# A change to a kernel

A Trainium2 kernel in raw Bass. Each change is traced through the code before it is run; then its result is given, and at the end why.

## The inputs

From the reference program:

~~~python
kernel_name = 'mk_vit_tower_d1_tok_img768_r4_f95233'
~~~

The reference program's inputs, by name, type and shape:

~~~text
x: float32 [64, 3, 96, 96]
L0_tok_proj_w: float32 [192, 768]
L0_tok_proj_b: float32 [192]
L0_tok_cls_token: float32 [1, 1, 192]
L0_tok_pos_embedding: float32 [1, 37, 192]
L0_attn_W_lin: float32 [576, 192]
L0_attn_b_lin: float32 [576]
L0_attn_conv_w: float32 [576, 1, 3]
L0_attn_conv_b: float32 [576]
L0_attn_W_out: float32 [192, 192]
L0_attn_b_out: float32 [192]
L0_attn_h_param: float32 [2, 192, 512]
L0_attn_win_b: float32 [1, 192, 1]
L0_attn_alphas: float32 [1, 192, 1]
L0_attn_Bmat: float32 [2, 1, 192, 1]
L0_ffn_weights_in: float32 [21, 192]
L0_ffn_weights_out: float32 [21, 192]
~~~

## The kernel

This version passes the check below. Parts that the changes do not touch are left out, as marked.

~~~python
from contextlib import ExitStack
import numpy as np
import concourse.bass as bass
from concourse import mybir
F32 = mybir.dt.float32
ALU = mybir.AluOpType
ACT = mybir.ActivationFunctionType
AX_X = mybir.AxisListType.X
IMAGES = 64
CHANNELS_IN, SIDE, PATCH = 3, 96, 16
PATCHES = (SIDE // PATCH) ** 2
SEQ = PATCHES + 1
HALF_ROWS = 126
ROWS = HALF_ROWS + 1
PAIR_IMAGES = 2 * HALF_ROWS // PATCHES
TILES = -(-IMAGES * PATCHES // HALF_ROWS)
TAIL_ROWS = IMAGES * PATCHES - (TILES - 1) * HALF_ROWS
D = 192
KDIM = CHANNELS_IN * PATCH * PATCH
KCH = KDIM // 128
GROUPS = 3
DG = D // GROUPS
ORDERS = 2
ZC = (ORDERS + 1) * D
ZCH = [(c, min(128, ZC - c)) for c in range(0, ZC, 128)]
EPS = 1e-5
MAXLEN = 512
NODES = 21
TREE = 31
BATCH = 4
USLOTS = 3 * BATCH
STEPS = [list(range(t, min(t + BATCH, TILES))) for t in range(0, TILES, BATCH)]
WIDE = 1 + BATCH * HALF_ROWS
SPARE_STEPS = [3]
GSEQ = GROUPS * SEQ
PITCH = 2 * SEQ
def run_words(channels):
    return (channels - 1) * PITCH + SEQ
BLK = 8
NBLK = DG // BLK
LATE = 3
HALVES = [sum(STEPS[:LATE], []), sum(STEPS[LATE:], [])]
def build(nc, xT, wproj, posb, wlinA, wlinB, convw, woutA, woutB, filt, fpar, lags, ident, wffi, wffo, out):
    ctx = ExitStack()
    with ctx:
        def sb(name, shape):
            return ctx.enter_context(nc.sbuf_tensor(name, shape, F32))
        def sem(name):
            return ctx.enter_context(nc.semaphore(name))
        bank = [ctx.enter_context(nc.psum_tensor(f"bank{i}", [128, 512], F32)) for i in range(8)]
        ident_sb = sb("ident_sb", [128, 128])
# ... lines 52 to 60 left out
        wffo_sb = sb("wffo_sb", [128, D])
# ... lines 62 to 75 left out
        ROW = (ORDERS + 1) * D
# ... lines 77 to 87 left out
        scratch = nc.dram_tensor("filter_rows", [ORDERS, D, PITCH], F32, kind="Internal").ap()
        tokens = nc.dram_tensor("token_rows", [IMAGES * PATCHES + 1, ROW], F32, kind="Internal").ap()
        toep_sb = [sb(f"toep{i}_sb", [128, DG * GSEQ]) for i in range(ORDERS)]
        toep = [m[0:GSEQ, :].rearrange("p (a b) -> p a b", b=GSEQ) for m in toep_sb]
        HALF_DG = DG // 2
        late_image = IMAGES - -(-run_words(HALF_DG) // (ORDERS * DG))
        strip1_sb = sb("strip1_sb", [GSEQ, run_words(HALF_DG)])
        STRIPS = [(0, 0, DG, toep_sb[1][0:GSEQ, 0:run_words(DG)]),
# ... lines 96 to 98 left out
        AHEAD = DG * GSEQ // (KCH * ROWS)
        def images(t):
            if t < BATCH:
                return xbuf[:, t, :]
            if t < BATCH + AHEAD:
                return toep_sb[0][:, (t - BATCH) * KCH * ROWS:(t - BATCH + 1) * KCH * ROWS]
            return xbuf[:, (t - AHEAD) % BATCH, :]
        def images_free(queue, t):
            if t >= BATCH + AHEAD:
                before = t - AHEAD - BATCH if t < AHEAD + 2 * BATCH else t - BATCH
                queue.wait_ge(tok_ready, before + 1)
        zflat = zc[:, 0].rearrange("p a b -> p (a b)")
        ytmp = [zflat[0:GSEQ, k * 512:(k + 1) * 512].rearrange("p (b d) -> p b d", d=BLK) for k in range(2)]
# ... lines 112 to 117 left out
        used = [0]
        def part(n):
            used[0] += n
            return tflat[:, used[0] - n:used[0]]
        act_ = [part(len(ts) * NODES).rearrange("p (t n) -> p t n", n=NODES) for ts in HALVES]
        sgn = [part(len(ts) * 15).rearrange("p (t n) -> p t n", n=15) for ts in HALVES]
        reach = [part(len(ts) * (TREE + 1)).rearrange("p (t n) -> p t n", n=TREE + 1) for ts in HALVES]
        coef = [part(len(ts) * (TREE + 1)).rearrange("p (t n) -> p t n", n=TREE + 1) for ts in HALVES]
        q = [part(len(ts) * 8).rearrange("p (t n) -> p t n", n=8) for ts in HALVES]
        last = [part(len(ts) * 6).rearrange("p (t n) -> p t n", n=6) for ts in HALVES]
        sums = [part(len(ts) * 2).rearrange("p (t n) -> p t n", n=2) for ts in HALVES]
        coefT = sb("coefT", [128, 2, BATCH * ROWS])
        warm = coefT[:, :, :].rearrange("p a b -> p (a b)")
        WARM_START, WARM_MOVE = 2, 4
# ... lines 132 to 182 left out
        h2_ready = sem("h2_ready")
# ... lines 184 to 187 left out
        n2_ready = sem("n2_ready")
        n2T_ready = sem("n2T_ready")
        n2T_copied = sem("n2T_copied")
        logit_ready = sem("logit_ready")
        gelu_ready = sem("gelu_ready")
        tree = sem("tree")
        coef_ready = sem("coef_ready")
        cT_ready = sem("cT_ready")
        cT_copied = sem("cT_copied")
        ffn_ready = sem("ffn_ready")
        f_copied = sem("f_copied")
        out_early = sem("out_early")
        out_ready = sem("out_ready")
        stored = sem("stored")
        BACK = {1: [0], 2: [1], 3: [2, 3]}
        BLOCKS_AT = {(1, 1): [0], (2, 0): [1], (2, 1): [2], (3, 0): [3, 4], (3, 1): [5, 6], (4, 0): [7, 8]}
        LAST = len(STEPS) - 1
        def back(g, c):
            return [STEPS[g][k] for k in BACK.get(c, []) if 0 <= g and k < len(STEPS[g])]
        def at(g, k):
            return STEPS[g][k:k + 1] if 0 <= g < len(STEPS) and k >= 0 else []
        def pairs_of(g):
            return list(range(STEPS[g][0] // 2, STEPS[g][-1] // 2 + 1))
        def order(g, k):
            return (k + 3) % len(ZCH) if g == LAST else k
        def columns(g):
            n = min(BATCH * HALF_ROWS, IMAGES * PATCHES - g * BATCH * HALF_ROWS)
            return slice(0 if g == 0 else 1, 1 + n), n // PATCHES
        def turned_in(g, c):
            return pairs_of(g)[c - 2:c - 1] if g < len(STEPS) and c >= 2 else []
        def turned_behind(t):
            p = (t - BATCH - 3) // BATCH * 2 + (t - BATCH - 3) % BATCH
            return [p] if t >= BATCH + 3 and (t - BATCH - 3) % BATCH < 2 else []
        def logits_behind(t):
            return [t // BATCH - 2] if t >= 2 * BATCH and t % BATCH == 1 else []
        PAIRS = [ts[k:k + 2] for ts in STEPS for k in range(0, len(ts), 2)]
        V_FIRST = STEPS[-1][:2], STEPS[-1][2:]
        TURNS = [list(range(s + a, min(s + b, IMAGES), 2))
                 for s in range(0, IMAGES, 2 * PAIR_IMAGES) for a, b in ((0, 8), (8, 14)) if s + a < IMAGES]
        def staged(t):
            return (spare if t // BATCH in SPARE_STEPS else stage)[0:ROWS, t % BATCH:]
        def gates(t):
            return staged(t)[:, 0, D:].rearrange("p (g a d) -> p g a d", g=GROUPS, a=ORDERS)
        def slot_free(queue, t):
            step = t // BATCH
            if step == SPARE_STEPS[0]:
                queue.wait_ge(tok_ready, TILES)
            elif step:
                p = (t - BATCH * (2 if step > SPARE_STEPS[0] else 1)) // 2
                queue.wait_ge(written[p], 16 * (2 if p == 0 else 1))
        def strips(queue, n):
            i, first, channels, dst = STRIPS[n]
            queue.wait_ge(filt_saved, 16 * 2)
            n_words = run_words(channels)
            for g in range(GROUPS):
                src = bass.AP(scratch.tensor, (i * D + g * DG + first) * PITCH, [[1, SEQ - 1], [1, n_words]])
                queue.dma_start(dst[g * SEQ:(g + 1) * SEQ - 1, :], src).then_inc(toep_in[n], 16)
            src = bass.AP(scratch.tensor, (i * D + first) * PITCH + SEQ - 1, [[DG * PITCH, GROUPS], [1, n_words]])
            queue.dma_start(dst[SEQ - 1:GSEQ:SEQ, :], src).then_inc(toep_in[n], 16)
        EARLY = LATE * BATCH // 2
        f_sb = [toep_sb[1][0:ROWS, k * 2 * D:(k + 1) * 2 * D] for k in range(EARLY)]
        def f_rows(p):
            return h[:, 2 * p:min(2 * p + 2, TILES)].rearrange("p t d -> p (t d)")
        def added(queue, p):
            if p < EARLY:
                queue.wait_ge(out_early, p + 1)
            else:
                queue.wait_ge(out_ready, p - EARLY + 1)
        DVE_SCALES = STEPS[-1][0]
        POOL_PAIR = DVE_SCALES // 2 - 1
        def to_memory(queue, t, n, rows, first, last, signal):
            dst = bass.AP(tokens.tensor, t * HALF_ROWS * ROW + first, [[ROW, rows], [HALF_ROWS * ROW, n], [1, last - first]])
            queue.dma_start(dst, staged(t)[1:1 + rows, 0:n, first:last]).then_inc(signal, 16)
        def v_back(queue, image, n, signal):
            for g in range(GROUPS):
                src = bass.AP(tokens.tensor, image * PATCHES * ROW + g * DG, [[ROW, PATCHES], [PATCHES * ROW, n], [1, DG]])
                queue.dma_start(V3[g * SEQ + 1:(g + 1) * SEQ, image:image + n], src).then_inc(signal, 16)
        def gates_back(queue, image, n, signal):
            w = ORDERS * DG
            for g in range(GROUPS):
                src = bass.AP(tokens.tensor, image * PATCHES * ROW + D + g * w, [[ROW, PATCHES], [PATCHES * ROW, n], [1, w]])
                queue.dma_start(G3[g * SEQ + 1:(g + 1) * SEQ, image:image + n].rearrange("p b a d -> p b (a d)"),
                                src).then_inc(signal, 16)
        def write_rows(queue, p):
            queue.wait_ge(gate_ready, 2 * p + 2)
            queue.wait_ge(vtok_ready, 2 * p + 2)
            to_memory(queue, 2 * p, 2, HALF_ROWS, 0, ROW, written[p])
            if p == 0:
                dst = bass.AP(tokens.tensor, IMAGES * PATCHES * ROW, [[ROW, 1], [1, ROW]])
                queue.dma_start(dst, staged(0)[0:1, 0]).then_inc(written[0], 16)
        def read_rows(queue, p, v_signal, g_signal):
            queue.wait_ge(written[p], 16 * (2 if p == 0 else 1))
            if PAIR_IMAGES * (p + 1) > late_image:
                queue.wait_ge(toep_made, 2 * GROUPS)
            v_back(queue, PAIR_IMAGES * p, PAIR_IMAGES, v_signal)
            gates_back(queue, PAIR_IMAGES * p, PAIR_IMAGES, g_signal)
        def position_zero(queue, v_signal, g_signal):
            queue.wait_ge(toep_made, 2 * GROUPS)
            w, at0 = ORDERS * DG, IMAGES * PATCHES * ROW
            for g in range(GROUPS):
                src = bass.AP(tokens.tensor, at0 + g * DG, [[ROW, 1], [0, IMAGES], [1, DG]])
                queue.dma_start(V3[g * SEQ:g * SEQ + 1], src).then_inc(v_signal, 16)
                src = bass.AP(tokens.tensor, at0 + D + g * w, [[ROW, 1], [0, IMAGES], [1, w]])
                queue.dma_start(G3[g * SEQ:g * SEQ + 1].rearrange("p b a d -> p b (a d)"), src).then_inc(g_signal, 16)
        def f_bank(p):
            return bank[(3, 0, 1, 4)[p % 4]]
        def cT_bank(g):
            return bank[5 if g % 2 else 7]
        THREE = len(ZCH) * (len(STEPS) - 2)
        def z_bank(n):
            return bank[4 + n % 2] if n < THREE else bank[(0, 5, 4)[(n - THREE) % 3]]
        def v_bank(t):
            return bank[1 if t % 2 else 7]
        def xs_bank(t):
            return bank[3 if t % 2 else 6]
        def tok_bank(t):
            return bank[t % 2 if t < 2 * BATCH else 0]
        def y_block(n):
            return bank[[0, 1, 4, 5][n % 4]][0:GSEQ, :].rearrange("p (b d) -> p b d", d=BLK)
        block = ctx.enter_context(nc.Block())
        @block.sync
        def _(sp):
            sp.dma_start(wproj_sb[:, 0:KCH // 2, :], wproj[:, 0:KCH // 2]).then_inc(w_first[0], 16)
            def load(t):
                sp.dma_start(images(t), xT[t]).then_inc(x_in[t], 16)
            load(0)
            sp.dma_start(wproj_sb[:, KCH // 2:, :], wproj[:, KCH // 2:]).then_inc(w_first[1], 16)
            sp.dma_start(posb_sb, posb).then_inc(w_pos, 16)
            for t in STEPS[0][1:]:
                load(t)
            for dst, src in ((ident_sb[:, :], ident), (wlinA_sb[:, :], wlinA), (wlinB_sb[:, :], wlinB),
                             (convw_sb[:, :, :], convw)):
                sp.dma_start(dst, src).then_inc(w_rest, 16)
            for t in range(BATCH, BATCH + AHEAD):
                load(t)
            for dst, src in ((woutA_sb[:, :], woutA), (woutB_sb[:, :], woutB),
                             (wffi_sb[:, :, :], wffi), (wffo_sb[:, :], wffo)):
                sp.dma_start(dst, src).then_inc(w_late, 16)
            sp.wait_ge(filt_step, 9)
            rows = scratch.rearrange("i r l -> r i l")
            sp.dma_start(rows[0:128], filt_sb[:, 0]).then_inc(filt_saved, 16)
            sp.dma_start(rows[128:D], filt_sb[0:64, 1]).then_inc(filt_saved, 16)
            for n in range(len(STRIPS)):
                strips(sp, n)
            for p in range(POOL_PAIR):
                write_rows(sp, p)
                if p:
                    read_rows(sp, p - 1, moved_v, moved_g)
            read_rows(sp, POOL_PAIR - 1, moved_v, moved_g)
            position_zero(sp, moved_v, moved_g)
            sp.wait_ge(vtok_ready, TILES)
            to_memory(sp, DVE_SCALES, 2, HALF_ROWS, 0, D, written_v)
            to_memory(sp, TILES - 1, 1, TAIL_ROWS, 0, D, written_v)
            sp.wait_ge(written_v, 16 * 2)
            image = DVE_SCALES // 2 * PAIR_IMAGES
            v_back(sp, image, IMAGES - image, tail_v)
            for p in range(len(PAIRS)):
                added(sp, p)
                ts = slice(2 * p, min(2 * p + 2, TILES))
                sp.dma_start(out[1:, ts, :], h[1:, ts, :]).then_inc(stored, 16)
                if p == 0:
                    zero = h[0:1, 0]
                    sp.dma_start(out[0:IMAGES, TILES, :],
                                 bass.AP(zero.tensor, zero.offset, [list(zero.ap[0]), [0, IMAGES], [1, D]])).then_inc(stored, 16)
            sp.wait_ge(stored, 16 * (len(PAIRS) + 1))
        @block.gpsimd
        def _(pool):
            for dst, src in ((filt_sb[:, :, :, :], filt), (fpar_sb[:, :, :], fpar), (lags_sb[:, :], lags)):
                pool.dma_start(dst, src).then_inc(w_filt, 16)
            nc.gpsimd.memset(neghalf[:, :], -0.5).then_inc(const_ready, 1)
            nc.gpsimd.memset(zc[:, :, :, :], 0.0).then_inc(const_ready, 1)
            nc.gpsimd.memset(ones_sb[:, :], 1.0).then_inc(const_ready, 1)
            def rsqrt(g, mv_sem, ve_sem, out_sem):
                ts = STEPS[g]
                pool.wait_ge(mv_sem, ts[-1] + 1)
                nc.gpsimd.tensor_scalar(vareps[:, 0:len(ts)], mv[:, ts[0]:ts[-1] + 1, 1], EPS, None,
                                        ALU.add).then_inc(ve_sem, 1)
                pool.wait_ge(ve_sem, g + 1)
                nc.gpsimd.tensor_tensor(rstd[:, ts[0]:ts[-1] + 1], vareps[:, 0:len(ts)], neghalf[:, 0:len(ts)],
                                        ALU.pow).then_inc(out_sem, 1)
            pool.wait_ge(const_ready, 3)
            rsqrt(0, mv_ready, ve_ready, rstd_ready)
            rsqrt(1, mv_ready, ve_ready, rstd_ready)
            rsqrt(2, mv_ready, ve_ready, rstd_ready)
            def softmax_scale(t):
                pool.wait_ge(exp_ready, 2 * t + 2)
                pool.wait_ge(rsum_ready, t + 1)
                for i in range(ORDERS):
                    s = gates(t)[:, :, i, :]
                    ins = nc.gpsimd.tensor_scalar(s, s, rsum[:, t, i:i + 1], None, ALU.mult)
                ins.then_inc(gate_ready, 1)
            for g in range(len(STEPS)):
                if STEPS[g][0] < DVE_SCALES:
                    for t in STEPS[g]:
                        if g + 3 < len(STEPS) and t == STEPS[g][len(STEPS[g + 3]) - 1]:
                            rsqrt(g + 3, mv_ready, ve_ready, rstd_ready)
                        softmax_scale(t)
            write_rows(pool, POOL_PAIR)
            read_rows(pool, POOL_PAIR, pool_v, pool_g)
            for g in range(len(STEPS)):
                rsqrt(g, mv2_ready, ve2_ready, rstd2_ready)
            for p in range(EARLY):
                pool.wait_ge(f_copied, p + 1)
                nc.gpsimd.tensor_tensor(f_rows(p), f_rows(p), f_sb[p], ALU.add).then_inc(out_early, 1)
        @block.scalar
        def _(act):
            def evac_T(src, pair, ready, copied, dstA, dstB):
                act.wait_ge(ready, pair + 1)
                half, k, n = 2 * pair // BATCH % 2, 2 * pair % BATCH, len(PAIRS[pair]) * HALF_ROWS
                lo = 1 if k else 0
                dst = slice(k * HALF_ROWS + lo, k * HALF_ROWS + 1 + n)
                nc.scalar.copy(dstA[:, half, dst], src[0:128, lo:1 + n]).then_inc(copied, 1)
                nc.scalar.copy(dstB[0:64, half, dst], src[0:64, 256 + lo:257 + n]).then_inc(copied, 1)
            act.wait_ge(w_filt, 16 * 3)
            for c in range(2):
                nc.scalar.activation(env[:, c], lags_sb[:, 0:SEQ], ACT.Exp, scale=fpar_sb[:, c, 0:1]).then_inc(env_exp, 1)
            act.wait_ge(w_rest, 16 * 4)
            act.wait_ge(const_ready, 3)
            def last_tap(g, c):
                n = len(ZCH) * g + c
                ch, (cols, _) = order(g, c), columns(g)
                m = ZCH[ch][1]
                act.wait_ge(z_ready, n + 1)
                if g >= 2 and c == 0:
                    act.wait_ge(v_ready, STEPS[g - 1][0])
                nc.scalar.activation(zc[0:m, g % 2, ch, cols], z_bank(n)[0:m, cols], ACT.Identity,
                                     bias=convw_sb[0:m, ch, 3:4], scale=convw_sb[0:m, ch, 2:3]).then_inc(tap2_ready, 1)
# ... lines 415 to 425 left out
            def exponentials(t):
                act.wait_ge(max_ready, t + 1)
                slot_free(act, t)
                for i in range(ORDERS):
                    nc.scalar.activation(
                        gates(t)[:, :, i, :],
                        xs_bank(t)[0:ROWS, i * D:(i + 1) * D].rearrange("p (g d) -> p g d", g=GROUPS),
                        ACT.Exp, bias=nmax[:, t, i:i + 1], accum_out=esum[:, t, i:i + 1]).then_inc(exp_ready, 1)
            def u_evac(p):
                evac_T(bank[2], p, uT_ready, uT_copied, uTA, uTB)
            def load(t):
                images_free(act, t)
                act.dma_start(images(t), xT[t]).then_inc(x_in[t], 16)
# ... lines 439 to 458 left out
            act.wait_ge(written_g, 16 * 2)
            act.wait_ge(toep_made, 2 * GROUPS)
            image = DVE_SCALES // 2 * PAIR_IMAGES
            gates_back(act, image, IMAGES - image, tail_g)
            def vT_evac(k):
                act.wait_ge(vT_ready, k + 1)
                s = k // 2
                if s >= 2 and k % 2 == 0:
                    act.wait_ge(o_ready, BATCH * (s - 1))
                A, B = vTA[s % 2], vTB[s % 2]
                n, first = len(TURNS[k]), 1 + k % 2 * 8 * PATCHES
                for side in range(2):
                    src = bank[k % 2][side * 64:side * 64 + 64, 0:n * GSEQ].rearrange("p (j g l) -> p g j l", g=GROUPS, l=SEQ)
                    for g, dst in enumerate((A[0:64], A[64:128], B[0:64])):
                        to = dst[:, first:first + 2 * n * PATCHES].rearrange("p (j s l) -> p s j l", s=2, l=PATCHES)[:, side]
                        nc.scalar.copy(to, src[:, g, :, 1:]).then_inc(vT_copied, 1)
                        if k == 0 and side == 0:
                            nc.scalar.copy(dst[:, 0:1], src[:, g, 0, 0:1]).then_inc(vT_copied, 1)
            def n2_evac(p):
                evac_T(bank[2], p, n2T_ready, n2T_copied, n2TA, n2TB)
            def gelu(k):
                act.wait_ge(logit_ready, k + 1)
                n = len(HALVES[k])
                logits = bank[3 if k == 0 else 6][0:ROWS, 0:n * NODES].rearrange("p (t n) -> p t n", n=NODES)
                nc.scalar.activation(act_[k], logits, ACT.Gelu).then_inc(gelu_ready, 1)
            def c_evac(g):
                act.wait_ge(cT_ready, g + 1)
                if g >= 2:
                    act.wait_ge(ffn_ready, 2 * (g - 1))
                n = len(STEPS[g]) * ROWS
                nc.scalar.copy(coefT[0:NODES, g % 2, 0:n], cT_bank(g)[0:NODES, 0:n]).then_inc(cT_copied, 1)
            vT_evac(0)
            for t in range(TILES):
                if t % 2 == 0 and t // 2 + 1 < len(TURNS):
                    vT_evac(t // 2 + 1)
                for p in turned_behind(t):
                    n2_evac(p)
                if LATE - 1 in logits_behind(t):
                    gelu(0)
            for p in range(sum(len(turned_behind(t)) for t in range(TILES)), len(PAIRS)):
                n2_evac(p)
            gelu(1)
            c_evac(0)
            for g in range(LATE):
                if g + 1 < LATE:
                    c_evac(g + 1)
                for p in pairs_of(g):
                    act.wait_ge(ffn_ready, p + 1)
                    nc.scalar.copy(f_sb[p], f_bank(p)[0:ROWS, 0:2 * D]).then_inc(f_copied, 1)
            for g in range(LATE, len(STEPS)):
                c_evac(g)
        @block.vector
        def _(dve):
            def tt(o, a, b, op):
                return nc.vector.tensor_tensor(o, a, b, op)
            nc.vector.memset(warm, 0.0).then_inc(warm_ready, 1)
            nc.vector.memset(uTB[64:128, :, :], 0.0).then_inc(ones_ready, 1)
            dve.wait_ge(ones_ready, 1)
            nc.vector.memset(uTB[64:65, :, :], 1.0).then_inc(ones_ready, 1)
            dve.wait_ge(w_pos, 16)
            tt(pos_sb[:, :, :], posb_sb[0:ROWS, :, 0], posb_sb[0:ROWS, :, 1], ALU.add).then_inc(pos_ready, 1)
            dve.wait_ge(pos_ready, 1)
            def moments(t, h_sem, st_sem, mv_sem):
                dve.wait_ge(h_sem, t + 1)
                nc.vector.bn_stats(stats[:, t % 2], h[:, t]).then_inc(st_sem, 1)
                dve.wait_ge(st_sem, t + 1)
                nc.vector.bn_aggr(mv[:, t], stats[:, t % 2]).then_inc(mv_sem, 1)
            def embed(t):
                dve.wait_ge(tok_ready, t + 1)
                tt(h[:, t], tok_bank(t)[0:ROWS, 0:D], pos_sb[:, t % 2], ALU.add).then_inc(h_ready, 1)
                moments(t, h_ready, st_ready, mv_ready)
            def normalise(ts, rstd_sem, out_sem):
                for t in ts:
                    dve.wait_ge(rstd_sem, t // BATCH + 1)
                    nc.vector.tensor_scalar(u[:, t % USLOTS], h[:, t], mv[:, t, 0:1], rstd[:, t:t + 1],
                                            ALU.subtract, ALU.mult).then_inc(out_sem, 1)
# ... lines 535 to 551 left out
            def maxima(t):
                dve.wait_ge(xs_ready, t + 1)
                nc.vector.tensor_reduce(nmax[:, t, :], xs_bank(t)[0:ROWS, 0:2 * D].rearrange("p (a d) -> p a d", a=2),
                                        AX_X, ALU.max, negate=True).then_inc(max_ready, 1)
            def v_tokens(t):
                dve.wait_ge(v_ready, t + 1)
                slot_free(dve, t)
                tt(staged(t)[:, 0, 0:D], v_bank(t)[0:ROWS, 0:D], u[:, t % USLOTS], ALU.add).then_inc(vtok_ready, 1)
            def inverse_sums(t):
                dve.wait_ge(exp_ready, 2 * t + 2)
                nc.vector.reciprocal(rsum[:, t, :], esum[:, t, :]).then_inc(rsum_ready, 1)
            f = filt_sb[:, :, :, 0:SEQ]
            done = [0]
            def step(*made):
                for ins in made:
                    ins.then_inc(filt_step, 1)
                    done[0] += 1
                dve.wait_ge(filt_step, done[0])
# ... lines 570 to 580 left out
            def filters_normed():
                dve.wait_ge(norm_all, 1)
                sums_ = bank[3][0:128, 0:ORDERS * SEQ].rearrange("p (i l) -> p i l", i=ORDERS)
                step(nc.vector.reciprocal(rnorm[:, :, 0:SEQ], sums_))
                step(*(tt(f[:, c], f[:, c], rnorm[:, :, 0:SEQ], ALU.mult) for c in range(2)))
                step(*(tt(f[:, c, :, SEQ - 1:SEQ], f[:, c, :, SEQ - 1:SEQ], fpar_sb[:, c, 2:4].unsqueeze(2), ALU.add) for c in range(2)))
# ... lines 587 to 633 left out
            for i in range(ORDERS):
                for k in range(NBLK):
# ... lines 636 to 638 left out
                    y = y_block(n)
                    tt(ytmp[n % 2], y, gate, ALU.mult).then_inc(gated, 1)
                    dve.wait_ge(gated, n + 1)
                    tt(v, v, ytmp[n % 2], ALU.add).then_inc(v_added, 1)
                    n += 1
            def residual(ts):
                for t in ts:
                    dve.wait_ge(o_ready, t + 1)
                    tt(h[:, t], bank[4 + t % 2][0:ROWS, 0:D], h[:, t], ALU.add).then_inc(h2_ready, 1)
                    moments(t, h2_ready, st2_ready, mv2_ready)
            steps = [0]
            FIRST_WALK = LATE * BATCH + BATCH + 2
            def link(ins):
                ins.then_inc(tree, 1)
                steps[0] += 1
                dve.wait_ge(tree, steps[0])
            def walk(k, part):
                ts = HALVES[k]
                a, s, r, c, qq = act_[k], sgn[k], reach[k], coef[k], q[k]
                nl = NODES - 1
                if part == 0:
                    dve.wait_ge(gelu_ready, k + 1)
                    logits = bank[3 if k == 0 else 6][0:ROWS, 0:len(ts) * NODES].rearrange("p (t n) -> p t n", n=NODES)
                    link(nc.vector.tensor_scalar(s, logits[:, :, 0:15], 0.0, None, ALU.is_gt))
                    nc.vector.tensor_copy(r[:, :, 2:3], s[:, :, 0:1])
                    nc.vector.tensor_scalar(r[:, :, 1:2], s[:, :, 0:1], -1.0, 1.0, ALU.mult, ALU.add)
                    link(tt(c[:, :, 2:3], a[:, :, 0:1], s[:, :, 0:1], ALU.mult))
                    link(tt(c[:, :, 1:2], a[:, :, 0:1], c[:, :, 2:3], ALU.subtract))
                elif part < 4:
                    lo, hi = 2 ** part - 1, 2 ** (part + 1) - 1
                    w = hi - lo
                    right = slice(2 * lo + 2, 2 * hi + 1, 2)
                    left = slice(2 * lo + 1, 2 * hi, 2)
                    tt(r[:, :, right], r[:, :, lo:hi], s[:, :, lo:hi], ALU.mult)
                    link(tt(qq[:, :, 0:w], r[:, :, lo:hi], a[:, :, lo:hi], ALU.mult))
                    tt(r[:, :, left], r[:, :, lo:hi], r[:, :, right], ALU.subtract)
                    link(tt(c[:, :, right], qq[:, :, 0:w], s[:, :, lo:hi], ALU.mult))
                    link(tt(c[:, :, left], qq[:, :, 0:w], c[:, :, right], ALU.subtract))
                elif part == 4:
                    nc.vector.tensor_reduce(sums[k][:, :, 0:1], c[:, :, nl:TREE], AX_X, ALU.add)
                    link(nc.vector.tensor_reduce(sums[k][:, :, 1:2], r[:, :, nl:TREE], AX_X, ALU.add))
                    link(nc.vector.tensor_copy(r[:, :, nl:nl + 1], sums[k][:, :, 1:2]))
                    link(tt(last[k], r[:, :, 15:NODES], a[:, :, 15:NODES], ALU.mult))
                else:
                    link(nc.vector.tensor_reduce(sums[k][:, :, 1:2], last[k], AX_X, ALU.add))
                    link(tt(sums[k][:, :, 0:1], sums[k][:, :, 0:1], sums[k][:, :, 1:2], ALU.add))
                    link(nc.vector.scalar_tensor_tensor(c[:, :, nl:nl + 1], a[:, :, nl:nl + 1], 5.0,
                                                        sums[k][:, :, 0:1], ALU.mult, ALU.add))
                    nc.vector.memset(c[:, :, 0:1], 0.0).then_inc(coef_ready, 1)
            for t in range(TILES):
                residual([t])
                if t and t % BATCH == 0:
                    g = t // BATCH - 1
                    if g >= 3:
                        dve.wait_ge(n2T_ready, STEPS[g - 3][-1] // 2 + 1)
                    normalise(STEPS[g], rstd2_ready, n2_ready)
                if t >= FIRST_WALK:
                    walk(0, t - FIRST_WALK)
            normalise(STEPS[-1], rstd2_ready, n2_ready)
            for part in range(TILES - FIRST_WALK, 6):
                walk(0, part)
            for part in range(6):
                walk(1, part)
            for p in range(EARLY, len(PAIRS)):
                dve.wait_ge(ffn_ready, p + 1)
                tt(f_rows(p), f_bank(p)[0:ROWS, 0:len(PAIRS[p]) * D], f_rows(p), ALU.add).then_inc(out_ready, 1)
        @block.tensor
        def _(pe):
            mm = nc.tensor.matmul
            def warm_up(n, width=512, into=2):
                for _ in range(n):
                    mm(bank[into][:, 0:width], warm[:, 0:128], warm[:, 0:width], start=True, stop=True)
# ... lines 711 to 724 left out
            def turn(p, src_sem, ready, copied):
                pe.wait_ge(src_sem, PAIRS[p][-1] + 1)
                if p:
                    pe.wait_ge(copied, 2 * p)
                for k in reversed(range(len(PAIRS[p]))):
                    s = u[:, PAIRS[p][k] % USLOTS, :]
                    nc.tensor.transpose(bank[2][0:128, k * HALF_ROWS:k * HALF_ROWS + ROWS], s[:, 0:128],
                                        ident_sb[0:ROWS, 0:ROWS])
                for k in reversed(range(len(PAIRS[p]))):
                    s = u[:, PAIRS[p][k] % USLOTS, :]
                    ins = nc.tensor.transpose(bank[2][0:64, 256 + k * HALF_ROWS:256 + k * HALF_ROWS + ROWS], s[:, 128:D],
                                              ident_sb[0:ROWS, 0:ROWS])
                ins.then_inc(ready, 1)
# ... lines 738 to 748 left out
            def rows_of(t):
                return slice(t % BATCH * HALF_ROWS, t % BATCH * HALF_ROWS + ROWS)
# ... lines 751 to 759 left out
            def turn_v(t):
                g = t // BATCH
                pe.wait_ge(zc_ready, len(ZCH) * g + (2 if g == LAST else len(ZCH)))
                if t >= 2:
                    pe.wait_ge(vtok_ready, t - 1)
                nc.tensor.transpose(v_bank(t)[0:ROWS, 0:128], zc[:, g % 2, 3, rows_of(t)], ident_sb[:, :])
                nc.tensor.transpose(v_bank(t)[0:ROWS, 128:D], zc[0:64, g % 2, 4, rows_of(t)],
                                    ident_sb[0:64, 0:64]).then_inc(v_ready, 1)
# ... lines 768 to 820 left out
            def v_turn(k):
                if k >= 2:
                    pe.wait_ge(vT_copied, 6 * (k - 1) + GROUPS)
                for j, image in enumerate(TURNS[k]):
                    ins = nc.tensor.transpose(bank[k % 2][0:128, j * GSEQ:(j + 1) * GSEQ],
                                              V3[:, image:image + 2, :].rearrange("p b d -> p (b d)"),
                                              ident_sb[0:GSEQ, 0:GSEQ])
                ins.then_inc(vT_ready, 1)
            def project(t):
                s, cols = t // BATCH, rows_of(t)
                pe.wait_ge(vT_copied, 6 * (t // 2 + 1 if t < TILES - 1 else len(TURNS)) + GROUPS)
                if t >= 2:
                    pe.wait_ge(h2_ready, t - 1)
                mm(bank[4 + t % 2][0:ROWS, 0:D], vTA[s % 2][:, cols], woutA_sb[:, :], start=True, stop=False)
                mm(bank[4 + t % 2][0:ROWS, 0:D], vTB[s % 2][:, cols], woutB_sb[:, :], start=False,
                   stop=True).then_inc(o_ready, 1)
            def logits(g):
                pe.wait_ge(n2T_copied, 2 * (pairs_of(g)[-1] + 1))
                half = 0 if g < LATE else 1
                for t in STEPS[g]:
                    o = (t - HALVES[half][0]) * NODES
                    dst = bank[3 if half == 0 else 6][0:ROWS, o:o + NODES]
                    c = t % BATCH * HALF_ROWS
                    mm(dst, n2TA[:, g % 2, c:c + ROWS], wffi_sb[:, 0, :], start=True, stop=False)
                    ins = mm(dst, n2TB[:, g % 2, c:c + ROWS], wffi_sb[:, 1, :], start=False, stop=True)
                if g in (LATE - 1, len(STEPS) - 1):
                    ins.then_inc(logit_ready, 1)
            def c_turn(g):
                half = 0 if g < LATE else 1
                pe.wait_ge(coef_ready, half + 1)
                if g >= 2:
                    pe.wait_ge(cT_copied, g - 1)
                for k, t in enumerate(STEPS[g]):
                    ins = nc.tensor.transpose(cT_bank(g)[0:NODES, k * ROWS:(k + 1) * ROWS],
                                              coef[half][:, t - HALVES[half][0], 0:NODES], ident_sb[0:ROWS, 0:ROWS])
                ins.then_inc(cT_ready, 1)
            def tree_out(g):
                pe.wait_ge(cT_copied, g + 1)
                for k, p in enumerate(pairs_of(g)):
                    if p >= 4:
                        if p - 4 < EARLY:
                            pe.wait_ge(f_copied, p - 3)
                        else:
                            pe.wait_ge(out_ready, p - 3 - EARLY)
                    for m in range(len(PAIRS[p])):
                        ins = mm(f_bank(p)[0:ROWS, m * D:(m + 1) * D],
                                 coefT[:, g % 2, (2 * k + m) * ROWS:(2 * k + m + 1) * ROWS],
                                 wffo_sb[:, :], start=True, stop=True)
                    ins.then_inc(ffn_ready, 1)
            turned = 0
            v_turn(0)
# ... lines 872 to 877 left out
                    turned += 1
                for g in logits_behind(t):
                    logits(g)
            for g in range(TILES // BATCH - 1, len(STEPS)):
                for p in pairs_of(g):
                    if p >= turned:
                        warm_up(1, 256, into=7)
                        turn(p, n2_ready, n2T_ready, n2T_copied)
                warm_up(1, 256, into=7)
                logits(g)
            for lot in (range(LATE), range(LATE, len(STEPS))):
                c_turn(lot[0])
                for g in lot:
                    if g + 1 in lot:
                        c_turn(g + 1)
                    tree_out(g)
_SHAPE_OUT = [ROWS, TILES + 1, D]
def _laid_out(i):
    a = {k: np.asarray(v) for k, v in i.items()}
    side = SIDE // PATCH
    f = np.float32
    p = a["x"].reshape(IMAGES, CHANNELS_IN, side, PATCH, side, PATCH).transpose(0, 2, 4, 1, 3, 5)
    x = np.zeros((TILES, ROWS, KDIM), f)
    flat = np.zeros((TILES * HALF_ROWS, KDIM), f)
    flat[:IMAGES * PATCHES] = p.reshape(IMAGES * PATCHES, KDIM)
    x[:, 1:] = flat.reshape(TILES, HALF_ROWS, KDIM)
    xT = x.reshape(TILES, ROWS, KCH, 128).transpose(0, 3, 2, 1).reshape(TILES, 128, KCH * ROWS)
    wproj = a["L0_tok_proj_w"].T.reshape(KCH, 128, D).transpose(1, 0, 2)
    posb = np.zeros((128, 2, 2, D), f)
    where = 1 + np.arange(2 * HALF_ROWS).reshape(2, HALF_ROWS).T % PATCHES
    posb[1:ROWS, :, 0], posb[1:ROWS, :, 1] = a["L0_tok_pos_embedding"][0][where], a["L0_tok_proj_b"]
    posb[0, :, 0], posb[0, :, 1] = a["L0_tok_pos_embedding"][0, 0], a["L0_tok_cls_token"][0, 0]
    wl = a["L0_attn_W_lin"].T
    wlinB = np.zeros((128, ZC), f)
    wlinB[:64], wlinB[64] = wl[128:], a["L0_attn_b_lin"]
    cw = np.zeros((len(ZCH) * 128, 6), f)
    cw[:ZC, 0:3], cw[:ZC, 3] = a["L0_attn_conv_w"][:, 0], a["L0_attn_conv_b"]
    cw[:, 4], cw[:, 5] = cw[:, 1], cw[:, 0]
    convw = cw.reshape(len(ZCH), 128, 6).transpose(1, 0, 2)
    wo = a["L0_attn_W_out"].T
    woutB = np.zeros((128, D), f)
    woutB[:64], woutB[64] = wo[128:], a["L0_attn_b_out"]
    filt = np.zeros((2 * 128, ORDERS, PITCH), f)
    filt[:D, :, 0:SEQ] = a["L0_attn_h_param"][:, :, :SEQ].transpose(1, 0, 2)[:, :, ::-1]
    fpar = np.zeros((2 * 128, 4), f)
    fpar[:D, 0], fpar[:D, 1] = a["L0_attn_alphas"].reshape(D), a["L0_attn_win_b"].reshape(D)
    fpar[:D, 2:4] = a["L0_attn_Bmat"].reshape(ORDERS, D).T
    lags = np.zeros((128, SEQ + GROUPS), f)
    lags[:, :SEQ] = (np.arange(SEQ, dtype=f) / f(MAXLEN - 1)).astype(f)[::-1]
    lags[:GSEQ, SEQ:] = np.arange(GSEQ)[:, None] // SEQ == np.arange(GROUPS)
    wi = np.zeros((256, NODES), f)
    wi[:D] = a["L0_ffn_weights_in"].T
    wffi = wi.reshape(2, 128, NODES).transpose(1, 0, 2)
    return dict(xT=xT, wproj=wproj, posb=posb, wlinA=wl[:128], wlinB=wlinB, convw=convw,
                woutA=wo[:128], woutB=woutB,
                filt=filt.reshape(2, 128, ORDERS, PITCH).transpose(1, 0, 2, 3),
                fpar=fpar.reshape(2, 128, 4).transpose(1, 0, 2), lags=lags, ident=np.eye(128, dtype=f), wffi=wffi,
                wffo=np.concatenate([a["L0_ffn_weights_out"], np.zeros((128 - NODES, D), f)]))
def kernel(**inputs):
# ... lines 937 to 940 left out
    for name, a in _laid_out(inputs).items():
        a = np.ascontiguousarray(a)
        arrays[f"in_{name}"] = a
        args.append(nc.dram_tensor(f"in_{name}", a.shape, F32, kind="ExternalInput").ap())
    out = nc.dram_tensor("out_rows", _SHAPE_OUT, F32, kind="ExternalOutput").ap()
# ... lines 946 to 951 left out
~~~

## The check

Each version is built for the chip and then run in the instruction-level simulator with its race detector on. The run must end, and the outputs must be finite and agree with the reference within bounds. A version can fail by a data race, a semaphore race, a deadlock, NaN or inf, wrong values, a read of memory that it has not written, or a refusal by the build. The simulator fills memory that was never written with NaN and refuses most reads of bytes that still belong to an earlier tile.

## Change 1, to the kernel above

~~~diff
--- before.py
+++ after.py
@@ -38,8 +38,9 @@
     return (channels - 1) * PITCH + SEQ
 BLK = 8
 NBLK = DG // BLK
-LATE = 3
-HALVES = [sum(STEPS[:LATE], []), sum(STEPS[LATE:], [])]
+LOTS = [[0, 1], [2, 3], [4]]
+LOT_TILES = [sum((STEPS[g] for g in lot), []) for lot in LOTS]
+LOT_OF = [k for k, lot in enumerate(LOTS) for _ in lot]
 def build(nc, xT, wproj, posb, wlinA, wlinB, convw, woutA, woutB, filt, fpar, lags, ident, wffi, wffo, out):
     ctx = ExitStack()
     with ctx:
@@ -119,13 +120,11 @@
         def part(n):
             used[0] += n
             return tflat[:, used[0] - n:used[0]]
-        act_ = [part(len(ts) * NODES).rearrange("p (t n) -> p t n", n=NODES) for ts in HALVES]
-        sgn = [part(len(ts) * 15).rearrange("p (t n) -> p t n", n=15) for ts in HALVES]
-        reach = [part(len(ts) * (TREE + 1)).rearrange("p (t n) -> p t n", n=TREE + 1) for ts in HALVES]
-        coef = [part(len(ts) * (TREE + 1)).rearrange("p (t n) -> p t n", n=TREE + 1) for ts in HALVES]
-        q = [part(len(ts) * 8).rearrange("p (t n) -> p t n", n=8) for ts in HALVES]
-        last = [part(len(ts) * 6).rearrange("p (t n) -> p t n", n=6) for ts in HALVES]
-        sums = [part(len(ts) * 2).rearrange("p (t n) -> p t n", n=2) for ts in HALVES]
+        SHARES = TREE + TREE - 15
+        act_ = [part(len(ts) * NODES).rearrange("p (t n) -> p t n", n=NODES) for ts in LOT_TILES]
+        reach = [part(len(ts) * TREE).rearrange("p (t n) -> p t n", n=TREE) for ts in LOT_TILES]
+        coef = [part(len(ts) * SHARES).rearrange("p (t n) -> p t n", n=SHARES) for ts in LOT_TILES]
+        stay = [part(len(ts)).rearrange("p (t n) -> p t n", n=1) for ts in LOT_TILES]
         coefT = sb("coefT", [128, 2, BATCH * ROWS])
         warm = coefT[:, :, :].rearrange("p a b -> p (a b)")
         WARM_START, WARM_MOVE = 2, 4
@@ -195,7 +194,6 @@
         cT_ready = sem("cT_ready")
         cT_copied = sem("cT_copied")
         ffn_ready = sem("ffn_ready")
-        f_copied = sem("f_copied")
         out_early = sem("out_early")
         out_ready = sem("out_ready")
         stored = sem("stored")
@@ -244,8 +242,7 @@
                 queue.dma_start(dst[g * SEQ:(g + 1) * SEQ - 1, :], src).then_inc(toep_in[n], 16)
             src = bass.AP(scratch.tensor, (i * D + first) * PITCH + SEQ - 1, [[DG * PITCH, GROUPS], [1, n_words]])
             queue.dma_start(dst[SEQ - 1:GSEQ:SEQ, :], src).then_inc(toep_in[n], 16)
-        EARLY = LATE * BATCH // 2
-        f_sb = [toep_sb[1][0:ROWS, k * 2 * D:(k + 1) * 2 * D] for k in range(EARLY)]
+        EARLY = len(LOT_TILES[0]) // 2
         def f_rows(p):
             return h[:, 2 * p:min(2 * p + 2, TILES)].rearrange("p t d -> p (t d)")
         def added(queue, p):
@@ -290,7 +287,12 @@
                 src = bass.AP(tokens.tensor, at0 + D + g * w, [[ROW, 1], [0, IMAGES], [1, w]])
                 queue.dma_start(G3[g * SEQ:g * SEQ + 1].rearrange("p b a d -> p b (a d)"), src).then_inc(g_signal, 16)
         def f_bank(p):
-            return bank[(3, 0, 1, 4)[p % 4]]
+            return bank[(0, 1, 4)[p % 3]]
+        def logit_bank(k):
+            return bank[6 if k == 1 else 3]
+        def logits_of(k):
+            n = len(LOT_TILES[k])
+            return logit_bank(k)[0:ROWS, 0:n * NODES].rearrange("p (t n) -> p t n", n=NODES)
         def cT_bank(g):
             return bank[5 if g % 2 else 7]
         THREE = len(ZCH) * (len(STEPS) - 2)
@@ -386,9 +388,6 @@
             read_rows(pool, POOL_PAIR, pool_v, pool_g)
             for g in range(len(STEPS)):
                 rsqrt(g, mv2_ready, ve2_ready, rstd2_ready)
-            for p in range(EARLY):
-                pool.wait_ge(f_copied, p + 1)
-                nc.gpsimd.tensor_tensor(f_rows(p), f_rows(p), f_sb[p], ALU.add).then_inc(out_early, 1)
         @block.scalar
         def _(act):
             def evac_T(src, pair, ready, copied, dstA, dstB):
@@ -478,9 +477,7 @@
                 evac_T(bank[2], p, n2T_ready, n2T_copied, n2TA, n2TB)
             def gelu(k):
                 act.wait_ge(logit_ready, k + 1)
-                n = len(HALVES[k])
-                logits = bank[3 if k == 0 else 6][0:ROWS, 0:n * NODES].rearrange("p (t n) -> p t n", n=NODES)
-                nc.scalar.activation(act_[k], logits, ACT.Gelu).then_inc(gelu_ready, 1)
+                nc.scalar.activation(act_[k], logits_of(k), ACT.Gelu).then_inc(gelu_ready, 1)
             def c_evac(g):
                 act.wait_ge(cT_ready, g + 1)
                 if g >= 2:
@@ -493,19 +490,23 @@
                     vT_evac(t // 2 + 1)
                 for p in turned_behind(t):
                     n2_evac(p)
-                if LATE - 1 in logits_behind(t):
+                if LOTS[0][-1] in logits_behind(t):
                     gelu(0)
-            for p in range(sum(len(turned_behind(t)) for t in range(TILES)), len(PAIRS)):
-                n2_evac(p)
-            gelu(1)
-            c_evac(0)
-            for g in range(LATE):
-                if g + 1 < LATE:
-                    c_evac(g + 1)
+            def rows_out(g):
                 for p in pairs_of(g):
                     act.wait_ge(ffn_ready, p + 1)
-                    nc.scalar.copy(f_sb[p], f_bank(p)[0:ROWS, 0:2 * D]).then_inc(f_copied, 1)
-            for g in range(LATE, len(STEPS)):
+                    nc.scalar.copy(f_rows(p), f_bank(p)[0:ROWS, 0:2 * D]).then_inc(out_early, 1)
+            n2_evac(6)
+            c_evac(0)
+            n2_evac(7)
+            c_evac(1)
+            n2_evac(8)
+            gelu(1)
+            n2_evac(9)
+            rows_out(0)
+            gelu(2)
+            rows_out(1)
+            for g in (2, 3, 4):
                 c_evac(g)
         @block.vector
         def _(dve):
@@ -647,44 +648,41 @@
                     tt(h[:, t], bank[4 + t % 2][0:ROWS, 0:D], h[:, t], ALU.add).then_inc(h2_ready, 1)
                     moments(t, h2_ready, st2_ready, mv2_ready)
             steps = [0]
-            FIRST_WALK = LATE * BATCH + BATCH + 2
-            def link(ins):
-                ins.then_inc(tree, 1)
-                steps[0] += 1
+            FIRST_WALK = TILES - 4
+            def link(*made):
+                for ins in made:
+                    ins.then_inc(tree, 1)
+                    steps[0] += 1
                 dve.wait_ge(tree, steps[0])
             def walk(k, part):
-                ts = HALVES[k]
-                a, s, r, c, qq = act_[k], sgn[k], reach[k], coef[k], q[k]
-                nl = NODES - 1
+                n, nl = len(LOT_TILES[k]), NODES - 1
+                a, r, c = act_[k], reach[k], coef[k]
+                def halves(m, lo, hi):
+                    return m[:, :, lo:hi].rearrange("p t (m s) -> p t m s", s=2)
+                def twice(m, lo, hi):
+                    return m[:, :, lo:hi].unsqueeze(3).broadcast_to([ROWS, n, hi - lo, 2])
+                def level(lo):
+                    to = halves(r, 2 * lo + 1, 4 * lo + 3)
+                    return tt(to, to, twice(r, lo, 2 * lo + 1), ALU.mult)
                 if part == 0:
+                    dve.wait_ge(logit_ready, k + 1)
+                    inner = logits_of(k)[:, :, 0:15]
+                    link(nc.vector.tensor_scalar(r[:, :, 2:TREE:2], inner, 0.0, None, ALU.is_gt),
+                         nc.vector.tensor_scalar(r[:, :, 1:TREE:2], inner, 0.0, None, ALU.is_le))
+                    link(level(1))
+                elif part == 1:
+                    link(level(3), nc.vector.memset(c[:, :, 0:1], 0.0))
+                    link(level(7))
+                elif part == 2:
                     dve.wait_ge(gelu_ready, k + 1)
-                    logits = bank[3 if k == 0 else 6][0:ROWS, 0:len(ts) * NODES].rearrange("p (t n) -> p t n", n=NODES)
-                    link(nc.vector.tensor_scalar(s, logits[:, :, 0:15], 0.0, None, ALU.is_gt))
-                    nc.vector.tensor_copy(r[:, :, 2:3], s[:, :, 0:1])
-                    nc.vector.tensor_scalar(r[:, :, 1:2], s[:, :, 0:1], -1.0, 1.0, ALU.mult, ALU.add)
-                    link(tt(c[:, :, 2:3], a[:, :, 0:1], s[:, :, 0:1], ALU.mult))
-                    link(tt(c[:, :, 1:2], a[:, :, 0:1], c[:, :, 2:3], ALU.subtract))
-                elif part < 4:
-                    lo, hi = 2 ** part - 1, 2 ** (part + 1) - 1
-                    w = hi - lo
-                    right = slice(2 * lo + 2, 2 * hi + 1, 2)
-                    left = slice(2 * lo + 1, 2 * hi, 2)
-                    tt(r[:, :, right], r[:, :, lo:hi], s[:, :, lo:hi], ALU.mult)
-                    link(tt(qq[:, :, 0:w], r[:, :, lo:hi], a[:, :, lo:hi], ALU.mult))
-                    tt(r[:, :, left], r[:, :, lo:hi], r[:, :, right], ALU.subtract)
-                    link(tt(c[:, :, right], qq[:, :, 0:w], s[:, :, lo:hi], ALU.mult))
-                    link(tt(c[:, :, left], qq[:, :, 0:w], c[:, :, right], ALU.subtract))
-                elif part == 4:
-                    nc.vector.tensor_reduce(sums[k][:, :, 0:1], c[:, :, nl:TREE], AX_X, ALU.add)
-                    link(nc.vector.tensor_reduce(sums[k][:, :, 1:2], r[:, :, nl:TREE], AX_X, ALU.add))
-                    link(nc.vector.tensor_copy(r[:, :, nl:nl + 1], sums[k][:, :, 1:2]))
-                    link(tt(last[k], r[:, :, 15:NODES], a[:, :, 15:NODES], ALU.mult))
+                    link(tt(halves(c, 1, TREE), halves(r, 1, TREE), twice(a, 0, 15), ALU.mult),
+                         tt(c[:, :, TREE:TREE + nl - 15], r[:, :, 15:nl], a[:, :, 15:nl], ALU.mult),
+                         tt(c[:, :, TREE + nl - 15:SHARES], r[:, :, nl:TREE],
+                            a[:, :, nl:NODES].broadcast_to([ROWS, n, TREE - nl]), ALU.mult))
                 else:
-                    link(nc.vector.tensor_reduce(sums[k][:, :, 1:2], last[k], AX_X, ALU.add))
-                    link(tt(sums[k][:, :, 0:1], sums[k][:, :, 0:1], sums[k][:, :, 1:2], ALU.add))
-                    link(nc.vector.scalar_tensor_tensor(c[:, :, nl:nl + 1], a[:, :, nl:nl + 1], 5.0,
-                                                        sums[k][:, :, 0:1], ALU.mult, ALU.add))
-                    nc.vector.memset(c[:, :, 0:1], 0.0).then_inc(coef_ready, 1)
+                    link(nc.vector.tensor_reduce(stay[k], c[:, :, nl:SHARES], AX_X, ALU.add))
+                    nc.vector.scalar_tensor_tensor(c[:, :, nl:nl + 1], a[:, :, nl:nl + 1], 5.0,
+                                                   stay[k], ALU.mult, ALU.add).then_inc(coef_ready, 1)
             for t in range(TILES):
                 residual([t])
                 if t and t % BATCH == 0:
@@ -692,13 +690,13 @@
                     if g >= 3:
                         dve.wait_ge(n2T_ready, STEPS[g - 3][-1] // 2 + 1)
                     normalise(STEPS[g], rstd2_ready, n2_ready)
-                if t >= FIRST_WALK:
+                if FIRST_WALK <= t < TILES - 1:
                     walk(0, t - FIRST_WALK)
             normalise(STEPS[-1], rstd2_ready, n2_ready)
-            for part in range(TILES - FIRST_WALK, 6):
-                walk(0, part)
-            for part in range(6):
-                walk(1, part)
+            walk(0, 3)
+            for k in (1, 2):
+                for part in range(4):
+                    walk(k, part)
             for p in range(EARLY, len(PAIRS)):
                 dve.wait_ge(ffn_ready, p + 1)
                 tt(f_rows(p), f_bank(p)[0:ROWS, 0:len(PAIRS[p]) * D], f_rows(p), ALU.add).then_inc(out_ready, 1)
@@ -836,36 +834,40 @@
                    stop=True).then_inc(o_ready, 1)
             def logits(g):
                 pe.wait_ge(n2T_copied, 2 * (pairs_of(g)[-1] + 1))
-                half = 0 if g < LATE else 1
+                k = LOT_OF[g]
+                if k == 2:
+                    pe.wait_ge(coef_ready, 1)
                 for t in STEPS[g]:
-                    o = (t - HALVES[half][0]) * NODES
-                    dst = bank[3 if half == 0 else 6][0:ROWS, o:o + NODES]
+                    o = (t - LOT_TILES[k][0]) * NODES
+                    dst = logit_bank(k)[0:ROWS, o:o + NODES]
                     c = t % BATCH * HALF_ROWS
                     mm(dst, n2TA[:, g % 2, c:c + ROWS], wffi_sb[:, 0, :], start=True, stop=False)
                     ins = mm(dst, n2TB[:, g % 2, c:c + ROWS], wffi_sb[:, 1, :], start=False, stop=True)
-                if g in (LATE - 1, len(STEPS) - 1):
+                if g == LOTS[k][-1]:
                     ins.then_inc(logit_ready, 1)
             def c_turn(g):
-                half = 0 if g < LATE else 1
-                pe.wait_ge(coef_ready, half + 1)
+                lot = LOT_OF[g]
+                pe.wait_ge(coef_ready, lot + 1)
+                pe.wait_ge(h2_ready, TILES)
                 if g >= 2:
                     pe.wait_ge(cT_copied, g - 1)
                 for k, t in enumerate(STEPS[g]):
                     ins = nc.tensor.transpose(cT_bank(g)[0:NODES, k * ROWS:(k + 1) * ROWS],
-                                              coef[half][:, t - HALVES[half][0], 0:NODES], ident_sb[0:ROWS, 0:ROWS])
+                                              coef[lot][:, t - LOT_TILES[lot][0], 0:NODES], ident_sb[0:ROWS, 0:ROWS])
                 ins.then_inc(cT_ready, 1)
             def tree_out(g):
                 pe.wait_ge(cT_copied, g + 1)
                 for k, p in enumerate(pairs_of(g)):
-                    if p >= 4:
-                        if p - 4 < EARLY:
-                            pe.wait_ge(f_copied, p - 3)
-                        else:
-                            pe.wait_ge(out_ready, p - 3 - EARLY)
-                    for m in range(len(PAIRS[p])):
+                    if p >= 3:
+                        before = p - 3
+                        added(pe, before)
+                    for m, t in enumerate(PAIRS[p]):
                         ins = mm(f_bank(p)[0:ROWS, m * D:(m + 1) * D],
                                  coefT[:, g % 2, (2 * k + m) * ROWS:(2 * k + m + 1) * ROWS],
-                                 wffo_sb[:, :], start=True, stop=True)
+                                 wffo_sb[:, :], start=True, stop=p >= EARLY)
+                        if p < EARLY:
+                            ins = mm(f_bank(p)[0:ROWS, m * D:(m + 1) * D], ident_sb[0:ROWS, 0:ROWS], h[:, t, :],
+                                     start=False, stop=True)
                     ins.then_inc(ffn_ready, 1)
             turned = 0
             v_turn(0)
@@ -878,19 +880,24 @@
                     turned += 1
                 for g in logits_behind(t):
                     logits(g)
-            for g in range(TILES // BATCH - 1, len(STEPS)):
-                for p in pairs_of(g):
-                    if p >= turned:
-                        warm_up(1, 256, into=7)
-                        turn(p, n2_ready, n2T_ready, n2T_copied)
-                warm_up(1, 256, into=7)
-                logits(g)
-            for lot in (range(LATE), range(LATE, len(STEPS))):
-                c_turn(lot[0])
-                for g in lot:
-                    if g + 1 in lot:
-                        c_turn(g + 1)
-                    tree_out(g)
+            def n2_turn(p):
+                turn(p, n2_ready, n2T_ready, n2T_copied)
+            n2_turn(6)
+            c_turn(0)
+            n2_turn(7)
+            c_turn(1)
+            n2_turn(8)
+            logits(3)
+            tree_out(0)
+            n2_turn(9)
+            logits(4)
+            tree_out(1)
+            c_turn(2)
+            c_turn(3)
+            tree_out(2)
+            c_turn(4)
+            tree_out(3)
+            tree_out(4)
 _SHAPE_OUT = [ROWS, TILES + 1, D]
 def _laid_out(i):
     a = {k: np.asarray(v) for k, v in i.items()}
~~~

### Trace

1. The hunks, in diff order.
 - Constants: `LATE`/`HALVES` become `LOTS`, `LOT_TILES` (8, 8 and 3 tiles) and `LOT_OF` = [0,0,1,1,2].
 - `tflat` parts: `act_`, `reach` (31), `coef` (47) and `stay` (1) per tile. `sgn`, `q`, `last` and `sums` go.
 - Semaphore `f_copied` goes. `EARLY` goes from 6 to 4, and `f_sb` goes.
 - `f_bank` cycles banks 0, 1, 4. `logit_bank` gives bank 3, 6, 3.
 - GpSimd loses the final adds.
 - ScalarE: `gelu` uses `logits_of`, the tail is unrolled, and `rows_out` writes `h` from PSUM.
 - VectorE: `link` takes several instructions, `walk` is rewritten into four parts, and `FIRST_WALK` = 15.
 - TensorE: `logits`, `c_turn` and `tree_out` change (identity matmul of `h`), and the tail is unrolled without warm-ups.

2. Constants. 64*36 = 2304 rows over 126 gives `TILES` = 19. `STEPS` is 0-3, 4-7, 8-11, 12-15, 16-18, and there are 10 pairs. `turned_behind` yields p0..p5 at t = 7, 8, 11, 12, 15, 16, so pairs 6..9 remain, which matches the unrolled tails. `logits_behind` yields g = 0, 1, 2 at t = 9, 13, 17, leaving 3 and 4. `TURNS` has 9 entries, so the `vT_copied` total is 6*9+3 = 57.

3. Space. Old parts took 116 words per tile: 116*19 = 2204. New ones take 21+31+47+1 = 100, or 1900. They lie in the prefix that was used before. The definition of `tflat` is in left-out lines, so what it aliases is not visible. Writes to it now start at `gelu(0)` at t = 13 instead of t = 17. Nothing printed shows a live owner then.

4. Does the new walk compute the old one? Old: `c[child] = r[parent]*a[parent]*s`, which is r[child]*a[parent]. New part 0: slice 2:31:2 has 15 entries (`is_gt`), 1:31:2 has 15 (`is_le`). `level(1)`: r[3:7] times r[1:3] doubled. `level(3)`: r[7:15] times r[3:7]. `level(7)`: r[15:31] times r[7:15]. Part 2: c[1:31] = r[1:31]*a[0:15] doubled, c[31:36] = r[15:20]*a[15:20], c[36:47] = r[20:31]*a[20]. The reduce over c[20:47] equals the old sum of c[20:31], r*a over 15..19, and (sum of r[20:31])*a[20]. The final `scalar_tensor_tensor` has the same 5.0 factor. Values agree up to rounding.

5. Hazards inside the walk. Each level is linked before the next. The three writes of part 2 are disjoint. `c[:, :, 0:1]` is memset in part 1 and linked. The reduce that reads c[20] is waited before c[20] is overwritten, and that last instruction carries `coef_ready`. Every read byte has a writer: c 0 by memset, 1..46 by part 2.

6. Operand shapes. `halves` and `twice` are [127, n, m, 2], three element dimensions beyond the partition, with step 0 innermost on an input only. The Trainium skill describes the tensor_tensor layout as three 3-D patterns and takes partitions separately, so three element dimensions fit. Only one tensor input comes from PSUM, in the `tensor_scalar`s.

7. Logit banks. Lot 0 fills bank 3 with 8*21 = 168 columns, lot 1 fills bank 6, and lot 2 fills 63 columns of bank 3. `logits(2)` at t = 17 is the first new write to bank 6. Its old readers, `maxima` and `exponentials`, precede the `vT_evac` work on ScalarE whose `vT_copied` TensorE has awaited. Lot 2 over bank 3: `pe.wait_ge(coef_ready, 1)` follows VectorE's `gelu_ready` wait, so both bank 3 readers are finished. `logit_ready` rises after g = 1, 3, 4, for waits of 1, 2, 3.

8. Can ScalarE and VectorE read one logit bank together? Before, `walk` part 0 waited `gelu_ready`. Now it has `dve.wait_ge(logit_ready, k + 1)`, the same wait as `gelu(k)`. For k = 1, VectorE after `walk(0, 3)` and ScalarE after `n2_evac(8)` can both start on bank 6 when `logit_ready` reaches 2. These are two reads, so no value depends on order. The Trainium skill's PSUM page says that reads by two engines of one bank and quadrant at once also raise a collision on silicon. Nothing orders this pair. Whether the simulator's detector counts read against read is not shown, so this stays open as a real hardware hazard.

9. n2T buffers. Half is (p//2)%2. `n2_evac(6)` and `n2_evac(7)` overwrite half 1 after `logits(1)` (t = 13), since `n2T_ready` 7 comes from a later TensorE instruction and matmuls complete in order. `n2_evac(8)` overwrites half 0 after `logits(2)`. `logits(3)` waits 16 and `logits(4)` waits 20. Bank 2 is guarded by `copied` 2*p = 12, 14, 16, 18.

10. Start of the tail. Bank 5 (`c_turn(1)`) and bank 4 (p = 2) last held projections of tiles 17 and 18. The added `pe.wait_ge(h2_ready, TILES)` covers VectorE's reads of both. Banks 0 and 1 held V transposes, and `project(16)` waited for 57. Bank 7's only recent printed writers are on TensorE.

11. Identity matmul. For p = 0..3, group m: `start=True` coefficient matmul, then `start=False` identity on the same 127 rows and 192 columns. Group m = 1 clears the bank's bits only after group m = 0 is complete, so its sum stays. Contraction is 127 partitions on both operands. `h` of tiles 0..7 is final by `h2_ready` 19.

12. `rows_out` writes `h` after `ffn_ready` p+1, carried by the pair's last matmul, so the identity's read is finished. `bn_stats` reads of those tiles precede later `h2_ready` increments through the `st2_ready` wait. The normalise reads precede `n2_ready`, which TensorE awaited. SP stores wait `out_early`, now raised once per pair by ScalarE. Removing GpSimd's adds leaves no orphan wait on `f_copied`.

13. Bank reuse in `tree_out`. p = 3 waits `out_early` 1; p = 4, 5, 6 wait 2, 3, 4; p = 7, 8, 9 wait `out_ready` 1, 2, 3. With p%3 each is the exact previous user of the bank.

14. Deadlock walk.
 - TensorE `n2_turn(6)` needs `n2_ready` 14, from normalise(3) at t = 16. `c_turn(0)` needs `coef_ready` 1, from `walk(0, 3)` after the last normalise, which needs no tail work of TensorE.
 - ScalarE: evac 6, c 0, evac 7, c 1, evac 8 pairs with turn 6, c 0, turn 7, c 1, turn 8.
 - `gelu(1)` is released by `logits(3)`, evac 9 by turn 9, and `rows_out(0)` by `tree_out(0)`, which lies before turn 9.
 - `tree_out(1)` p = 3 needs `out_early` 1, given. `gelu(2)` needs `logits(4)`, issued before `tree_out(1)`.
 - `c_turn(2)` needs `coef_ready` 2, and VectorE needs only logits 3 and `gelu(1)`. `c_turn(4)` needs 3, released by `gelu(2)`.
 - `c_evac(2)`, `c_evac(3)`, `c_evac(4)` need `ffn_ready` 2, 4, 6, from `tree_out` 0, 1, 2. TensorE has issued `tree_out(2)` before `c_turn(4)`. VectorE's adds begin at `ffn_ready` 5. No cycle.

15. cT banks. `c_turn(2)`, `c_turn(3)`, `c_turn(4)` wait `cT_copied` 1, 2, 3 for banks 7, 5, 7. Overwriting `coefT`, also the warm buffer, follows `cT_ready`, after all earlier TensorE reads. Unwritten node rows keep the zeros of the initial memset.

16. Weighing. Arithmetic, waits and buffer reuse close. The riskiest new data access is the identity matmul's read of `h` against ScalarE's in-place write, closed by `act.wait_ge(ffn_ready, p + 1)`. The one open point is step 8, unordered reads of bank 6 by two engines, which would be reported as a bank conflict if the detector counts reads. Since reads do not race on data, a pass is the likelier forecast, with B as the alternative.

Verdict before the run: it passes the check (chance of passing: 70 in 100).

### Result

The version failed with a data race.

~~~text
PsumBankConflict: PSUM bank conflict (core 0): DVE READ(bank3) and the earlier Activation READ(bank3) both use PSUM bank 3, partitions 0-31, and nothing orders them: the earlier instruction is Activation instruction #165 and engine DVE is only synchronized with Activation instructions through #164.
Prior Instruction I-609 : ACT Activation wait:S[logit_ready]>=1 out=[dt.float32@toep0_sb_set:[[7104, 127], [1, 168]]] in=[dt.float32@bank3_set:[[512, 127], [1, 168]], 0, 1, 0] func=ActivationFunctionType.Gelu  update:S[gelu_ready]++1
Current Instruction I-1336 : DVE TensorScalarPtr wait:S[logit_ready]>=1 out=[dt.float32@toep0_sb_set+401:[[7104, 127], [31, 8], [2, 15]]] in=[dt.float32@bank3_set:[[512, 127], [21, 8], [1, 15]], 0] op0=AluOpType.is_gt reverse0=False op1=AluOpType.bypass reverse1=False apply_transpose=False is_tensor_scalar_addr=False is_scalar_tensor_tensor=False is_tensor_tensor_scan=False negate_second_output=False  update:S[tree]++1
~~~

## Trying a fix

Step 8 found this pair; the message shows it in lot 0: Activation I-609 (`gelu(0)`) and DVE I-1336 (`walk` part 0) read bank 3 after the same `logit_ready` >= 1. Part 0 must await `gelu_ready`, for every lot, as the old walk did.

~~~diff
--- before.py
+++ after.py
@@ -666,5 +666,5 @@
                     return tt(to, to, twice(r, lo, 2 * lo + 1), ALU.mult)
                 if part == 0:
-                    dve.wait_ge(logit_ready, k + 1)
+                    dve.wait_ge(gelu_ready, k + 1)
                     inner = logits_of(k)[:, :, 0:15]
                     link(nc.vector.tensor_scalar(r[:, :, 2:TREE:2], inner, 0.0, None, ALU.is_gt),
~~~

`gelu_ready` rises once per lot when the bank read ends, so one line orders the pair in all three lots; the wait in part 2 becomes redundant. No cycle appears: `gelu(0)` needs only tensor work up to t = 13, `gelu(1)` needs `coef_ready` 1 from `walk(0, 3)`, and `gelu(2)` needs `tree_out(0)` and `logits(4)`. What the first stop hid, such as an owner of the aliased `tflat` words in left-out lines, is the remaining risk, judged small. Chance of passing: 88 in 100.

The patched version passed the check.

The run confirms that waiting for `gelu_ready` in part 0 removes the reported conflict; the patched version was not run on a chip. It cures the fault for all three lots, and gives up the overlap of the sign tests and of all the reach products that follow them with the same lot's Gelu. "Part 0 must await `gelu_ready`" is too strong: ScalarE waiting for part 0's reads would also order the pair. Part 2's wait is now spare.

## Why change 1 failed

Two engines may not read one bank and quadrant at once: the rule comes from the message and the Trainium skill's PSUM page. Before the change, part 0's wait for `gelu_ready` gave the order; the change moved it to part 2. A run on a chip could go wrong: the page measured error 1004 and mostly wrong data for overlapping reads. Lot 0's reads may lie apart in time; lot 1's are likely to overlap (not run).

The trace in hindsight. Step 8 found the missing order and recalled that colliding reads are a hazard. Step 16 then let the point be outweighed because "reads do not race on data". The cited page says that colliding reads return wrong data, which also contradicts step 8's own remark that "no value depends on order". With no wait between the two reads, a failure was the forecast to make. Step 8 also worked out only k = 1 on bank 6. The pair that failed is k = 0 on bank 3, visible from `logit_bank(0)`, `gelu(0)` at t = 13 and `FIRST_WALK` = 15. The recounted numbers hold in step 3 (116 and 100 words), step 13 (the waits) and step 14 (the `ffn_ready` thresholds 2, 4 and 6).

To carry over. When a change lets two engines access the same PSUM bank and quadrant, require that waits, direct or through other instructions, order one access after the other, even if both are reads. Test it for the first lot as well as the later ones.
